# A change to a kernel

A Trainium2 kernel in raw Bass. Each change is traced through the code before it is run; then its result is given, and at the end why.

## The inputs

From the reference program:

~~~python
kernel_name = 'mk_xattn_ffn_d2_seqx_r8_369f1e'
~~~

The reference program's inputs, by name, type and shape:

~~~text
x: float32 [32, 64, 128]
ctx_1024: float32 [32, 64, 128]
mask_Bx1x1xS2_ff0: float32 [32, 1, 1, 64]
L0_xattn_w_q: float32 [128, 128]
L0_xattn_b_q: float32 [128]
L0_xattn_w_k: float32 [128, 128]
L0_xattn_b_k: float32 [128]
L0_xattn_w_v: float32 [128, 128]
L0_xattn_b_v: float32 [128]
L0_xattn_w_o: float32 [128, 128]
L0_xattn_b_o: float32 [128]
L0_ffn_shared_gate: float32 [128, 352]
L0_ffn_shared_up: float32 [128, 352]
L0_ffn_shared_down: float32 [352, 128]
L0_ffn_routed_gate: float32 [7, 128, 352]
L0_ffn_routed_up: float32 [7, 128, 352]
L0_ffn_routed_down: float32 [7, 352, 128]
L0_ffn_Wr: float32 [128, 7]
L0_ffn_routing_bias: float32 [7]
L1_xattn_tgt_bias: float32 [1, 1, 64, 64]
L1_xattn_src_wq: float32 [128, 128]
L1_xattn_src_bq: float32 [128]
L1_xattn_src_wk: float32 [128, 128]
L1_xattn_src_bk: float32 [128]
L1_xattn_src_wv: float32 [128, 128]
L1_xattn_src_bv: float32 [128]
L1_xattn_src_wo: float32 [128, 128]
L1_xattn_src_bo: float32 [128]
L1_xattn_tgt_wq: float32 [128, 128]
L1_xattn_tgt_bq: float32 [128]
L1_xattn_tgt_wk: float32 [128, 128]
L1_xattn_tgt_bk: float32 [128]
L1_xattn_tgt_wv: float32 [128, 128]
L1_xattn_tgt_bv: float32 [128]
L1_xattn_tgt_wo: float32 [128, 128]
L1_xattn_tgt_bo: float32 [128]
L1_xattn_lstm_w: float32 [384, 512]
L1_xattn_lstm_b: float32 [512]
L1_xattn_ffn_w1: float32 [128, 512]
L1_xattn_ffn_b1: float32 [512]
L1_xattn_ffn_w2: float32 [512, 128]
L1_xattn_ffn_b2: float32 [128]
L1_ffn_wg: float32 [128, 8]
L1_ffn_w1: float32 [8, 128, 512]
L1_ffn_b1: float32 [8, 512]
L1_ffn_w2: float32 [8, 512, 128]
L1_ffn_b2: float32 [8, 128]
~~~

## The kernel

This version passes the check below. Parts that the changes do not touch are left out, as marked.

~~~python
from contextlib import ExitStack
import concourse.bass as bass
import numpy as np
from concourse import mybir
F32 = mybir.dt.float32
U32 = mybir.dt.uint32
I32 = mybir.dt.int32
F32R = mybir.dt.float32r
ALU = mybir.AluOpType
ACT = mybir.ActivationFunctionType
AX = mybir.AxisListType
P = 128
D = 128
B, S = 32, 64
T = B * S
NT = T // P
H, DK = 16, 8
RG = 4
HR = H // RG
NC = H // 2
E0, HID = 8, 352
NR = E0 - 1
CH = [(0, 128), (128, 128), (256, 96)]
E1, DFF = 8, 512
NF = DFF // P
CAP = int(1.25 * T / E1)
SL = [(0, 128), (128, 128), (256, 64)]
NSLOT = E1 * CAP
NOWHERE = 65536.0
QSCALE = float(DK) ** -0.5
EPS = 1e-5
GRP = T // 512
WARM = 2
WARM_EXP = 4
BURST = 20
WARM_LSTM = 5
NU0, NU1 = NT, 2 * NT
C_BQ, C_BK, C_BV = [0, 3, 6], [1, 4, 7], [2, 5, 8]
C_BO1, C_BO2 = 9, 10
C_LB, C_F1, C_B1 = 11, 15, 19
N_COLS = C_B1 + E1 * NF
def wait(eng, sem, value):
    if isinstance(value, int) and value <= 0:
        return
    eng.wait_ge(sem, value)
def steps(eng, n, step):
    step(0, 0)
    step(1, 1)
    if n > 4:
        with eng.Fori(1, n // 2 - 1) as g:
            step(2 * g, 0)
            step(2 * g + 1, 1)
    step(n - 2, 0)
    step(n - 1, 1)
def build(nc, io, out):
    with ExitStack() as ctx:
        def sb(name, shape, dt=F32):
            return ctx.enter_context(nc.sbuf_tensor(name, shape, dt))
        def psum(name, shape):
            return ctx.enter_context(nc.psum_tensor(name, shape, F32))
        def sem(name):
            return ctx.enter_context(nc.semaphore(name))
        slots_in = nc.dram_tensor("slots_in", (NSLOT, D), F32, kind="Internal").ap()
        slots_out = nc.dram_tensor("slots_out", (NSLOT, D), F32, kind="Internal").ap()
        X = sb("X", [P, NT, D])
        xnT = sb("xnT", [P, T])
        G = sb("G", [P, S, 4 * B])
        big = G[:, :, :].rearrange("p t g -> p (t g)")
        hT = [big[:, i * 1536:(i + 1) * 1536].rearrange("p (c t) -> p c t", c=3) for i in range(2)]
        sg = [big[:, 3072 + i * 512:3584 + i * 512] for i in range(2)]
        F1T = [big[:, i * 2048:(i + 1) * 2048].rearrange("p (c t) -> p c t", c=4) for i in range(2)]
        XN = big[:, 4096:6144].rearrange("p (i d) -> p i d", i=NT)
        gath = big[:, 6144:8192].rearrange("p (i d) -> p i d", i=NT)
        ra, rbf = (big[:, 6144 + i * 1024:6144 + i * 1024 + NT * NR * NR].rearrange(
            "p (i e j) -> p i e j", i=NT, e=NR) for i in range(2))
        zeros = big[:, 0:NSLOT * D // P]
        warm = sb("warm", [P, 512], mybir.dt.bfloat16)
        xn = [sb("xn0", [P, 4, D]), big[:, 2560:3072].rearrange("p (t d) -> p t d", t=4)]
        st = sb("st", [P, NT, 6])
        mean = sb("mean", [P, NT])
        var = sb("var", [P, NT])
        guess = sb("guess", [P, NT], I32)
        rstd = sb("rstd", [P, NT])
        nw = sb("nw", [P, NT])
        kvs = [sb(f"kvs{i}", [P, P]) for i in range(2)]
        qT = [sb(f"qT{i}", [P, P]) for i in range(2)]
        kexp = [sb(f"kexp{i}", [P, HR, P]) for i in range(2)]
        vblk = [sb(f"vblk{i}", [P, NC, 2, 2, DK + 1]) for i in range(2)]
        sc = [sb(f"sc{i}", [P, H, S]) for i in range(2)]
        mx = [sb(f"mx{i}", [P, H]) for i in range(2)]
        PTs = [sb(f"PTs{i}", [P, NC, P]) for i in range(2)]
        rs = [sb(f"rs{i}", [P, H]) for i in range(2)]
        on = [sb(f"on{i}", [P, H, DK]) for i in range(2)]
        oT = [sb(f"oT{i}", [P, P]) for i in range(2)]
        xo = [sb(f"xo{i}", [P, D]) for i in range(2)]
        cT = sb("cT", [P, P])
        wat = sb("wat", [P, 12, D])
        wg = sb("wg", [P, E0, HID])
        wu = sb("wu", [P, E0, HID])
        wd = sb("wd", [P, E0, 3, D])
        lw = sb("lw", [P, 3, 4 * P])
        f1 = sb("f1", [P, 4 * P])
# ... lines 103 to 111 left out
        ident = sb("ident", [P, P])
        tri = sb("tri", [P, P])
        ones = sb("ones", [P, P])
        hm = sb("hm", [P, HR])
        small = sb("small", [P, NR * NR + 2 * E1])
        before = small[:, 0:NR * NR]
        rev = small[:, NR * NR:NR * NR + E1]
        ebase = small[:, NR * NR + E1:]
        lg = sb("lg", [P, NT, 8])
        r1 = sb("r1", [P, NT, 8])
        r2 = sb("r2", [P, NT, 8])
        r3 = sb("r3", [P, NT, 8])
        r4 = sb("r4", [P, NT, 8])
        r5 = sb("r5", [P, NT, 8])
        v1, v2, v3, v4, v5 = (sb(f"v{i}", [P, NT]) for i in range(1, 6))
        slot = sb("slot", [P, NT], U32)
        th = [sb(f"th{i}", [P, 4, B]) for i in range(2)]
        tc = [sb(f"tc{i}", [P, B]) for i in range(2)]
        c2 = [sb(f"c2{i}", [P, B]) for i in range(2)]
        la = [sb(f"la{i}", [P, B]) for i in range(2)]
        lb = [sb(f"lb{i}", [P, B]) for i in range(2)]
        h2 = [sb(f"h2{i}", [P, B]) for i in range(2)]
        with ExitStack() as parts_only:
            def part(name, n):
                return parts_only.enter_context(nc.sbuf_tensor(name, [P, n], F32R))
            xP = [part(f"xP{i}", T) for i in range(2)]
            wgP = [part(f"wgP{i}", E0 * HID) for i in range(2)]
            wuP = [part(f"wuP{i}", E0 * HID) for i in range(2)]
        Hall = sb("Hall", [P, B, S])
        xin = [sb(f"xin{i}", [P, 3, D]) for i in range(2)]
        xsT = [sb(f"xsT{i}", [P, CAP]) for i in range(2)]
        w1s = [sb(f"w1s{i}", [P, DFF]) for i in range(2)]
        w2s = [sb(f"w2s{i}", [P, NF, D]) for i in range(2)]
        hE = [sb(f"hE{i}", [P, NF, CAP]) for i in range(2)]
        yo = [sb(f"yo{i}", [P, 3, D]) for i in range(2)]
        SC = psum("SC", [P, RG, 512])
        PJ = psum("PJ", [P, 512])
        PT = psum("PT", [P, 2, 512])
        MI = psum("MI", [P, 512])
        TPB = [MI, PJ]
        names = """x_loaded consts_loaded attn_w_loaded moe0_w_loaded late_w_loaded zero_ready zero_stored
            prep_done prep_step
            ln_stats ln_newton ln_xn ln_transposed ln_evacuated logits_done logits_copied
            xn_kept x_split w_rounded w_split
            proj_done q_ready kexp_ready v_ready scores_done biased_done max_done soft_done exp_done
            pt_done pt_copied pv_done recip_done norm_done ot_done ot_copied wo_done xo_ready resid_done
            ct_ready g_done g_copied kv_copied bo_added b2_added
            route_one route_step sig_ready route_done
            gu_done silu_done h_done down_done acc_done
            gates_done tanh_done ab_done c_done tc_done h_ready h_kept
            f_done relu_done f2_done f_added
            gate_step gexp_ready onehot_ready count_done slots_ready scattered
            xin_transposed xin_copied e1_done e1_relu_a e1_relu_v e2_done y_ready
            gath_zero gathered combined out_stored""".split()
        s = {n: sem(n) for n in names}
        kv_loaded = [sem(f"kv_loaded{i}") for i in range(2)]
        xin_loaded = [sem(f"xin_loaded{i}") for i in range(2)]
        y_stored = [sem(f"y_stored{i}") for i in range(2)]
        N_CONST, N_ATTN, N_MOE, N_LATE = 9, 1, 5, 9
        block = ctx.enter_context(nc.Block())
        @block.sync
        def _(sp):
            sp.dma_start(X[:, :, :], io["x"].rearrange("(i p) d -> p i d", p=P)).then_inc(s["x_loaded"], 16)
            for dst, src in ((ident, "ident"), (cols, "cols"), (hm, "hm"), (small, "small"), (rows, "rows"),
                             (rb, "rb"), (tri, "tri"), (wr, "wr"), (wg1, "wg1")):
                sp.dma_start(dst[:].rearrange("p a b -> p (a b)") if len(dst.shape) == 3 else dst[:, :],
                             io[src]).then_inc(s["consts_loaded"], 16)
            sp.dma_start(wat[:, :, :], io["wat"]).then_inc(s["attn_w_loaded"], 16)
            def ctx_tile(i, p):
                sp.dma_start(kvs[p][:, :], io["ctxT"][:, bass.ds(i * P, P)]).then_inc(kv_loaded[p], 16)
            def load0(n, p):
                wait(sp, s["proj_done"], n - 1)
                ctx_tile(n, p)
            load0(0, 0)
            load0(1, 1)
            sp.dma_start(wg[:, :, :], io["wg"]).then_inc(s["moe0_w_loaded"], 16)
            sp.dma_start(wu[:, :, :], io["wu"]).then_inc(s["moe0_w_loaded"], 16)
            for c in range(2):
                sp.dma_start(wd[:, :, c, :], io["wd"][:, c * P:c * P + P, :].rearrange("e p d -> p e d")
                             ).then_inc(s["moe0_w_loaded"], 16)
            sp.dma_start(wd[0:96, :, 2, :], io["wd"][:, 256:352, :].rearrange("e p d -> p e d")
                         ).then_inc(s["moe0_w_loaded"], 16)
            with sp.Fori(1, NU0 // 2) as g:
                load0(2 * g, 0)
                load0(2 * g + 1, 1)
            for dst, src in ((lw[:, :, :], io["lw"]), (f1[:, :], io["f1"]),
                             (f2[:, :, :], io["f2"].rearrange("(c p) d -> p c d", p=P)),
                             (b2r[:, :, :], io["b2r"]),
                             (msk[0:64, :, :], io["msk"][0]), (msk[64:128, :, :], io["msk"][1]),
                             (tb[0:64, :], io["tb"]), (tb[64:128, :], io["tb"]), (ones[:, :], io["ones"])):
                sp.dma_start(dst, src).then_inc(s["late_w_loaded"], 16)
            sp.wait_ge(s["zero_ready"], 1)
            sp.dma_start(slots_in.rearrange("(p r) d -> p (r d)", p=P), zeros).then_inc(s["zero_stored"], 16)
            with sp.Fori(0, NT) as i:
                wait(sp, s["proj_done"], NU0 + 2 * i - 1)
                ctx_tile(i, 0)
            def store_expert(e, p):
                sp.wait_ge(s["y_ready"], e + 1)
                sp.dma_start(slots_out[bass.ds(e * CAP, 256), :].rearrange("(c p) d -> p c d", p=P),
                             yo[p][:, 0:2, :]).then_inc(y_stored[p], 16)
                sp.dma_start(slots_out[bass.ds(e * CAP + 256, 64), :], yo[p][0:64, 2, :]
                             ).then_inc(y_stored[p], 16)
            def load_expert(e, p):
                if not (isinstance(e, int) and e < 2):
                    store_expert(e - 2, p)
                wait(sp, s["e2_done"], e - 1)
                rows_e = slots_in[bass.ds(e * CAP, CAP), :]
                sp.dma_start(w1s[p][:, :], io["e1w1"][bass.ds(e * P, P), :]).then_inc(xin_loaded[p], 16)
                sp.dma_start(w2s[p][:, :, :], io["e1w2"][bass.ds(e * DFF, DFF), :].rearrange(
                    "(c p) d -> p c d", p=P)).then_inc(xin_loaded[p], 16)
                if isinstance(e, int) and e == 0:
                    sp.wait_ge(s["scattered"], 16 * NT)
                sp.dma_start(xin[p][:, 0:2, :], rows_e[0:256, :].rearrange("(c p) d -> p c d", p=P)
                             ).then_inc(xin_loaded[p], 16)
                sp.dma_start(xin[p][0:64, 2, :], rows_e[256:CAP, :]).then_inc(xin_loaded[p], 16)
            steps(sp, E1, load_expert)
            store_expert(E1 - 2, 0)
            store_expert(E1 - 1, 1)
            sp.wait_ge(s["combined"], NT)
            sp.dma_start(out.rearrange("(i p) d -> p i d", p=P), X[:, :, :]).then_inc(s["out_stored"], 16)
            sp.wait_ge(s["out_stored"], 16)
        @block.gpsimd
        def _(pool):
            k = [0]
            def link(ins):
                k[0] += 1
                ins.then_inc(s["prep_step"], 1)
                pool.wait_ge(s["prep_step"], k[0])
            pool.memset(zeros, 0.0).then_inc(s["zero_ready"], 1)
            for u in range(2):
                link(pool.memset(vblk[u][:, :, :, :, :], 0.0))
            for u in range(2):
                for h in range(2):
                    link(pool.memset(vblk[u][64 * h:64 * h + 64, :, :, h, DK:DK + 1], 1.0))
            link(pool.memset(warm[:, :], 0.0))
            link(pool.memset(c2[1][:, :], 0.0))
            pool.memset(h2[1][:, :], 0.0).then_inc(s["h_ready"], 1)
            pool.sem_inc(s["h_kept"], 2)
            pool.wait_ge(s["consts_loaded"], 16 * N_CONST)
            def scaled(ap, factor):
                link(pool.tensor_scalar(ap, ap, factor, None, ALU.mult))
# ... lines 253 to 262 left out
            pool.wait_ge(s["bo_added"], 1)
            pool.wait_ge(s["moe0_w_loaded"], 16 * N_MOE)
            def resid(n, p):
                pool.wait_ge(s["xo_ready"], n + 1)
                xt = X[:, bass.ds(n, 1), :].rearrange("p a d -> p (a d)")
                pool.tensor_tensor(xt, xo[p][:, :], xt, ALU.add).then_inc(s["resid_done"], 1)
            def resid2(e, _):
                for u, (w, parts) in enumerate(((wg, wgP), (wu, wuP))):
                    resid(2 * e + u, u)
                    src, hi, lo = w[:, bass.ds(e, 1), :].rearrange("p a k -> p (a k)"), *(
                        part[:, bass.ds(e * HID, HID)] for part in parts)
                    pool.tensor_copy(hi, src).then_inc(s["w_rounded"], 1)
                    pool.wait_ge(s["w_rounded"], 2 * e + u + 1)
                    pool.tensor_tensor(lo, src, hi, ALU.subtract).then_inc(s["w_split"], 1)
            pool.sem_inc(s["resid_done"], 2)
            steps(pool, NU0 // 2, resid2)
            for q in range(GRP):
                pool.wait_ge(s["ln_evacuated"], GRP + q + 1)
                pool.tensor_tensor(*(a[:, q * 512:q * 512 + 512] for a in (xP[1], xnT, xP[0])), ALU.subtract
                                   ).then_inc(s["x_split"], 1)
            pool.wait_ge(s["late_w_loaded"], 16 * N_LATE)
            scaled(lw[:, :, 0:P], 0.5)
            scaled(lw[:, :, 2 * P:4 * P], 0.5)
# ... lines 286 to 289 left out
            with pool.Fori(0, NT) as i:
                wait(pool, s["proj_done"], NU0 + 2 * i)
                pool.tensor_copy(kvs[1][:, :], xnT[:, bass.ds(i * P, P)]).then_inc(s["kv_copied"], 1)
            pool.tensor_tensor(X[:, :, :], X[:, :, :], rows[:, 1:2, :].broadcast_to([P, NT, D]), ALU.add
                               ).then_inc(s["b2_added"], 1)
            with pool.Fori(0, S // 2) as g:
                for u in range(2):
                    t = 2 * g + u
                    pool.wait_ge(s["h_ready"], t + 2)
                    pool.tensor_copy(Hall[:, :, bass.ds(t, 1)], h2[u][:, :].unsqueeze(2)).then_inc(s["h_kept"], 1)
            pool.wait_ge(s["f_added"], GRP)
            pool.memset(gath, 0.0).then_inc(s["gath_zero"], 1)
# ... lines 302 to 304 left out
            pool.wait_ge(s["slots_ready"], 1)
            pool.wait_ge(s["zero_stored"], 16)
            pool.wait_ge(s["xn_kept"], GRP)
            for i in range(NT):
                pool.indirect_dma_start(slots_in, bass.IndirectOffsetOnAxis(ap=slot[:, i:i + 1], axis=0),
                                        XN[:, i, :], None, bounds_check=NSLOT - 1, oob_is_err=False
                                        ).then_inc(s["scattered"], 16)
            pool.wait_ge(s["gath_zero"], 1)
            for u in range(2):
                pool.wait_ge(y_stored[u], 32 * E1 // 2)
            for i in range(NT):
                pool.indirect_dma_start(gath[:, i, :], None, slots_out,
# ... lines 317 to 320 left out
        def _(pe):
            pe.wait_ge(s["consts_loaded"], 16 * N_CONST)
            def ln_pass(r, w_logits):
                def logits(q):
                    pe.wait_ge(s["ln_evacuated"], r * GRP + q + 1)
                    wait(pe, s["logits_copied"], (r // 2) * GRP + q - 1)
                    for t in range(4):
                        i = 4 * q + t
                        last = pe.matmul(SC[:, q % 2, 8 * t:8 * t + 8], xnT[:, i * P:i * P + P], w_logits,
                                         start=True, stop=True)
                    last.then_inc(s["logits_done"], 1)
                for q in range(GRP):
                    pe.wait_ge(s["ln_xn"], r * GRP + q + 1)
                    wait(pe, s["ln_evacuated"], r * GRP + q - 1)
                    for t in range(4):
                        last = pe.transpose(TPB[q % 2][:, t * P:t * P + P], xn[q % 2][:, t, :], ident[:, :])
# ... lines 337 to 341 left out
            def proj(a, n, i, p):
# ... lines 343 to 350 left out
                else:
                    pe.wait_ge(s["kv_copied"], i + 1)
                wait(pe, s["v_ready"], n)
                if a == 2:
                    wait(pe, s["g_copied"], i - 1)
                keep_warm(PJ[:, :], WARM)
                xt = xnT[:, bass.ds(i * P, P)]
# ... lines 358 to 364 left out
            def keep_warm(bank, n):
                for _ in range(n):
                    pe.matmul(bank, warm[:, 0:P], warm[:, :], start=True, stop=True)
            def scores(n, p):
                pe.wait_ge(s["q_ready"], n + 1)
                pe.wait_ge(s["kexp_ready"], n + 1)
                wait(pe, s["soft_done"], n)
                for r in range(RG):
                    for b in range(2):
                        last = pe.matmul(SC[S * b:S * b + S, r, 0:HR * S], qT[p][32 * r:32 * r + 32, S * b:S * b + S],
                                         kexp[p][32 * r:32 * r + 32, :, S * b:S * b + S], start=True, stop=True)
                last.then_inc(s["scores_done"], 1)
            def probs_t(n, p):
                wait(pe, s["pt_copied"], n)
                keep_warm(PT[:, 0, :], WARM_EXP)
                pe.wait_ge(s["exp_done"], n + 1)
                for c in range(NC):
                    last = pe.transpose(PT[:, c // 4, (c % 4) * P:(c % 4) * P + P],
                                        sc[p][:, 2 * c:2 * c + 2, :], ident[:, :])
                last.then_inc(s["pt_done"], 1)
            def pv(n, p, last_wo):
                pe.wait_ge(s["pt_copied"], n + 1)
                pe.wait_ge(s["v_ready"], n + 1)
                last_wo()
                for c in range(NC):
                    for b in range(2):
                        last = pe.matmul(MI[S * b:S * b + S, 18 * c:18 * c + 18], PTs[p][:, c, S * b:S * b + S],
                                         vblk[p][:, c, b, :, :], start=True, stop=True)
                last.then_inc(s["pv_done"], 1)
            def out_t(n, p):
                pe.wait_ge(s["norm_done"], n + 1)
                pe.transpose(MI[:, 0:P], on[p][:, :, :], ident[:, :]).then_inc(s["ot_done"], 1)
            ln_pass(0, None)
            pe.wait_ge(s["attn_w_loaded"], 16 * N_ATTN)
            pe.wait_ge(s["prep_done"], 1)
            pe.wait_ge(s["ln_evacuated"], GRP)
            def known(v, *values):
                return isinstance(v, int) and v in values
            def out0(n, p):
                pe.wait_ge(s["ot_copied"], n + 1)
                pe.matmul(MI[:, 0:P], oT[p][:, :], wat[:, 3, :], start=True, stop=True).then_inc(s["wo_done"], 1)
            def step0(n, p):
                scores(n, p)
                if not known(n, 0, 1):
                    out_t(n - 2, p)
                if not known(n, NU0 - 1):
                    proj(0, n + 1, n + 1, 1 - p)
                if not known(n, 0, 1):
                    out0(n - 2, p)
                if not known(n, 0):
                    pv(n - 1, 1 - p, lambda: wait(pe, s["xo_ready"], n - 1))
                probs_t(n, p)
            proj(0, 0, 0, 0)
# ... lines 418 to 424 left out
            pe.wait_ge(s["ln_evacuated"], 2 * GRP)
            pe.wait_ge(s["moe0_w_loaded"], 16 * N_MOE)
            pe.wait_ge(s["logits_copied"], GRP)
            keep_warm(SC[:, 3, :], BURST)
            pe.wait_ge(s["w_split"], 2 * E0)
            pe.wait_ge(s["x_split"], GRP)
            with pe.Fori(0, GRP) as q:
                xq = [part[:, bass.ds(q * 512, 512)] for part in xP]
                def product(bank, parts, e, o, w):
                    pairs = ((0, 0), (0, 1), (1, 0))
                    for j, (a, b) in enumerate(pairs):
                        last = pe.matmul(bank, parts[a][:, e * HID + o:e * HID + o + w], xq[b], start=(j == 0), stop=(j == 2))
                    return last
                def down(e):
                    k = q * E0 + e
                    pe.wait_ge(s["h_done"], 3 * k + 3)
                    pe.wait_ge(s["acc_done"], k + 1)
                    for t in range(4):
                        for c, (_, w) in enumerate(CH):
                            last = pe.matmul(PT[:, e % 2, t * P:t * P + P], hT[e % 2][0:w, c, t * P:t * P + P],
                                             wd[0:w, e, c, :], start=(c == 0), stop=(c == 2))
                    last.then_inc(s["down_done"], 1)
                for e in range(E0):
                    for c, (o, w) in enumerate(CH):
                        a = 3 * e + c
                        pe.wait_ge(s["h_done"], q * 3 * E0 + a - 1) if a >= 2 else (
                            pe.wait_ge(s["acc_done"], q * E0 + 2))
                        product(SC[0:w, a % 2, :], wgP, e, o, w)
                        product(SC[0:w, 2 + a % 2, :], wuP, e, o, w).then_inc(s["gu_done"], 1)
                    if e:
                        down(e - 1)
# ... lines 456 to 458 left out
            def out1(i):
                pe.wait_ge(s["ot_copied"], NU0 + 2 * i + 2)
                pe.matmul(MI[:, 0:P], wat[:, 7, :], oT[0][:, :], start=True, stop=False)
                pe.matmul(MI[:, 0:P], wat[:, 11, :], oT[1][:, :], start=False, stop=True
                          ).then_inc(s["wo_done"], 1)
            def gates(i, n_proj):
                pe.wait_ge(s["ct_ready"], i + 1)
                pe.wait_ge(s["v_ready"], n_proj)
                xt = xnT[:, bass.ds(i * P, P)]
                for g in range(4):
                    pe.matmul(PJ[:, g * P:g * P + P], lw[:, 0, g * P:g * P + P], xt, start=True, stop=False)
                    last = pe.matmul(PJ[:, g * P:g * P + P], lw[:, 1, g * P:g * P + P], cT[:, :],
                                     start=False, stop=True)
                last.then_inc(s["g_done"], 1)
            def step1(i):
# ... lines 474 to 488 left out
                if not known(i, 0):
                    out1(i - 1)
                pv(n, 0, lambda: wait(pe, s["ct_ready"], i))
                probs_t(n + 1, 1)
            pe.wait_ge(s["ln_evacuated"], 3 * GRP)
# ... lines 494 to 509 left out
            with pe.Fori(0, S // 2) as g:
                for u in range(2):
                    t = 2 * g + u
                    pe.wait_ge(s["tanh_done"], t + 1)
                    pe.matmul(SC[:, u, 0:4 * B], ident[:, :], G[:, bass.ds(t, 1), :], start=True, stop=False)
                    keep_warm(SC[:, 2, :], WARM_LSTM)
                    pe.wait_ge(s["h_ready"], t + 1)
                    for k in range(4):
                        last = pe.matmul(SC[:, u, k * B:k * B + B], lw[:, 2, k * P:k * P + P], h2[1 - u][:, :],
                                         start=False, stop=(k == 3))
                    last.then_inc(s["gates_done"], 1)
            pe.wait_ge(s["h_kept"], S + 2)
            for q in range(GRP):
                hq = Hall[:, 8 * q:8 * q + 8, :]
                wait(pe, s["relu_done"], 4 * q)
                for c in range(4):
                    pe.matmul(SC[:, c, :], f1[:, c * P:c * P + P], hq, start=True, stop=True
                              ).then_inc(s["f_done"], 1)
                pe.wait_ge(s["relu_done"], 4 * q + 4)
                wait(pe, s["f_added"], q - 1)
                for t in range(4):
                    for c in range(4):
                        last = pe.matmul(PT[:, q % 2, t * P:t * P + P], F1T[q % 2][:, c, t * P:t * P + P],
                                         f2[:, c, :], start=(c == 0), stop=(c == 3))
                last.then_inc(s["f2_done"], 1)
            ln_pass(3, wg1[:, :])
            pe.wait_ge(s["onehot_ready"], 1)
            pe.wait_ge(s["ln_evacuated"], 4 * GRP)
            hot = r3[:, :, :].rearrange("p i e -> p (i e)")
            pe.matmul(PJ[:, 0:P], tri[:, :], hot, start=True, stop=True)
            pe.matmul(MI[:, 0:P], ones[:, :], hot, start=True, stop=True).then_inc(s["count_done"], 1)
            def expert_in(e, p):
                pe.wait_ge(xin_loaded[p], 64 * (e // 2 + 1) if isinstance(e, int) else 32 * (e - p) + 64)
                wait(pe, s["xin_copied"], e - 1)
                for c, (o, w) in enumerate(SL):
                    last = pe.transpose(PT[:, p, o:o + w], xin[p][0:w, c, :], ident[0:w, 0:w])
                last.then_inc(s["xin_transposed"], 1)
            def expert_mid(e, p):
                pe.wait_ge(s["xin_copied"], e + 1)
                for c in range(NF):
                    if c % 2 == 0:
                        wait(pe, s["e1_relu_a"], 2 * e - 1 + c // 2)
                    else:
                        wait(pe, s["e1_relu_v"], 2 * e - 1 + c // 2)
                    pe.matmul(SC[:, c, 0:CAP], w1s[p][:, c * P:c * P + P], xsT[p][:, :], start=True, stop=True
                              ).then_inc(s["e1_done"], 1)
            def expert_out(e, p):
                pe.wait_ge(s["e1_relu_a"], 2 * e + 2)
                pe.wait_ge(s["e1_relu_v"], 2 * e + 2)
                wait(pe, s["y_ready"], e - 1)
                for t, (o, w) in enumerate(SL):
                    for c in range(NF):
                        last = pe.matmul(TPB[p][0:w, t * P:t * P + P], hE[p][:, c, o:o + w], w2s[p][:, c, :],
                                         start=(c == 0), stop=(c == NF - 1))
                last.then_inc(s["e2_done"], 1)
            def expert(e, p):
                expert_mid(e, p)
                if not (isinstance(e, int) and e == E1 - 1):
                    expert_in(e + 1, 1 - p)
                expert_out(e, p)
            pe.wait_ge(s["slots_ready"], 1)
            with pe.Fori(0, 4) as _:
                keep_warm(SC[:, 3, :], BURST)
            expert_in(0, 0)
            steps(pe, E1, expert)
        @block.scalar
        def _(act):
            act.wait_ge(s["prep_done"], 1)
            def ln_pass(r):
                for q in range(GRP):
                    act.wait_ge(s["ln_transposed"], r * GRP + q + 1)
                    if r == 1:
                        act.activation(xP[0][:, q * 512:q * 512 + 512], TPB[q % 2][:, :], ACT.Copy)
                    act.activation(xnT[:, q * 512:q * 512 + 512], TPB[q % 2][:, :], ACT.Copy
                                   ).then_inc(s["ln_evacuated"], 1)
            def q_copy(a, n, p):
                act.wait_ge(s["proj_done"], n + 1)
                act.activation(qT[p][:, :], PJ[:, 0:P], ACT.Identity, bias=cols[:, C_BQ[a]:C_BQ[a] + 1],
                               scale=QSCALE).then_inc(s["q_ready"], 1)
            def exp(n, p):
                act.wait_ge(s["soft_done"], n + 1)
                act.activation(sc[p][:, :, :], sc[p][:, :, :], ACT.Exp).then_inc(s["exp_done"], 1)
            def pt_copy(n, p):
                act.wait_ge(s["pt_done"], n + 1)
                for h in range(2):
                    last = act.activation(PTs[p][:, 4 * h:4 * h + 4, :], PT[:, h, :].rearrange("p (c t) -> p c t", c=4),
                                          ACT.Copy)
                last.then_inc(s["pt_copied"], 1)
            def ot_copy(a, n, p):
                act.wait_ge(s["ot_done"], n + 1)
                act.activation(oT[p][:, :], MI[:, 0:P], ACT.Identity, bias=cols[:, C_BV[a]:C_BV[a] + 1]
                               ).then_inc(s["ot_copied"], 1)
            ln_pass(0)
            def known(v, *values):
                return isinstance(v, int) and v in values
            def xo_copy(n, p):
                act.wait_ge(s["wo_done"], n + 1)
                act.wait_ge(s["resid_done"], n + 1)
                act.activation(xo[p][:, :], MI[:, 0:P], ACT.Copy).then_inc(s["xo_ready"], 1)
            def step0(n, p):
                if not known(n, 0, 1):
                    ot_copy(0, n - 2, p)
                if not known(n, NU0 - 1):
                    q_copy(0, n + 1, 1 - p)
                if not known(n, 0, 1):
                    xo_copy(n - 2, p)
                exp(n, p)
                pt_copy(n, p)
# ... lines 618 to 626 left out
            with act.Fori(0, GRP) as q:
                for e in range(E0):
                    for c, (_, w) in enumerate(CH):
                        a = 3 * e + c
                        act.wait_ge(s["gu_done"], q * 3 * E0 + a + 1)
                        act.activation(sg[a % 2][0:w, :], SC[0:w, a % 2, :], ACT.Silu).then_inc(s["silu_done"], 1)
            ln_pass(2)
            def ct_copy(i):
                act.wait_ge(s["wo_done"], NU0 + i + 1)
                wait(act, s["g_done"], i)
                act.activation(cT[:, :], MI[:, 0:P], ACT.Identity, bias=cols[:, C_BO1:C_BO1 + 1]
                               ).then_inc(s["ct_ready"], 1)
            def g_copy(i):
                act.wait_ge(s["g_done"], i + 1)
                src = PJ[:, :].rearrange("p (g b t) -> p g b t", g=4, b=2)
                dst = G[:, :, :].rearrange("p t (g b) -> p g b t", g=4)[:, :, bass.ds(2 * i, 2), :]
                for g in range(4):
                    last = act.activation(dst[:, g, :, :], src[:, g, :, :], ACT.Identity,
                                          bias=cols[:, C_LB + g:C_LB + g + 1])
                last.then_inc(s["g_copied"], 1)
# ... lines 647 to 675 left out
            with act.Fori(0, S // 2) as g:
                for u in range(2):
                    t = 2 * g + u
                    act.wait_ge(s["gates_done"], t + 1)
                    act.activation(th[u][:, :, :], SC[:, u, 0:4 * B].rearrange("p (g b) -> p g b", g=4), ACT.Tanh
                                   ).then_inc(s["tanh_done"], 1)
                    act.wait_ge(s["c_done"], t + 1)
                    act.activation(tc[u][:, :], c2[u][:, :], ACT.Tanh, scale=0.5).then_inc(s["tc_done"], 1)
            for q in range(GRP):
                wait(act, s["f2_done"], q - 1)
                for c in range(4):
                    act.wait_ge(s["f_done"], 4 * q + c + 1)
                    act.activation(F1T[q % 2][:, c, :], SC[:, c, :], ACT.Relu, bias=cols[:, C_F1 + c:C_F1 + c + 1]
                                   ).then_inc(s["relu_done"], 1)
            ln_pass(3)
            act.wait_ge(s["gate_step"], 2)
            act.activation(r1[:, :, :], r1[:, :, :], ACT.Exp).then_inc(s["gexp_ready"], 1)
            def xin_copy(e, p):
                act.wait_ge(s["xin_transposed"], e + 1)
                act.activation(xsT[p][:, :], PT[:, p, 0:CAP], ACT.Copy).then_inc(s["xin_copied"], 1)
            def expert(e, p):
                wait(act, s["e2_done"], e - 1)
                for c in (0, 2):
                    act.wait_ge(s["e1_done"], NF * e + c + 1)
                    act.activation(hE[p][:, c, :], SC[:, c, 0:CAP], ACT.Relu,
                                   bias=cols[:, bass.ds(C_B1 + NF * e + c, 1)]).then_inc(s["e1_relu_a"], 1)
                if not (isinstance(e, int) and e == E1 - 1):
                    xin_copy(e + 1, 1 - p)
            xin_copy(0, 0)
            steps(act, E1, expert)
        @block.vector
        def _(dve):
            dve.wait_ge(s["x_loaded"], 16)
            newton = [0]
            def rsqrt():
                def link(ins):
                    newton[0] += 1
                    ins.then_inc(s["ln_newton"], 1)
                    dve.wait_ge(s["ln_newton"], newton[0])
                link(dve.tensor_tensor(mean[:, :], st[:, :, 1], st[:, :, 4], ALU.add))
                link(dve.tensor_scalar(mean[:, :], mean[:, :], 0.5, None, ALU.mult))
                link(dve.tensor_tensor(nw[:, :], st[:, :, 1], st[:, :, 4], ALU.subtract))
                link(dve.scalar_tensor_tensor(nw[:, :], nw[:, :], 0.25, nw[:, :], ALU.mult, ALU.mult))
                link(dve.tensor_tensor(var[:, :], st[:, :, 2], st[:, :, 5], ALU.add))
                link(dve.scalar_tensor_tensor(var[:, :], var[:, :], 1.0 / D, nw[:, :], ALU.mult, ALU.add))
                link(dve.tensor_scalar(var[:, :], var[:, :], EPS, None, ALU.add))
                link(dve.tensor_scalar(guess[:, :], var[:, :].bitcast(I32), 1, None, ALU.logical_shift_right))
                link(dve.tensor_scalar(rstd[:, :].bitcast(I32), guess[:, :], -1.0, float(0x5F3759DF), ALU.mult, ALU.add))
# ... lines 724 to 727 left out
            def ln_pass(r, copy_logits):
                def stats(i, p):
                    dve.bn_stats(st[:, bass.ds(i, 1), :].rearrange("p a d -> p (a d)"),
                                 X[:, bass.ds(i, 1), :].rearrange("p a d -> p (a d)")).then_inc(s["ln_stats"], 1)
                steps(dve, NT, stats)
                dve.wait_ge(s["ln_stats"], (r + 1) * NT)
                rsqrt()
                def logits(q):
                    dve.wait_ge(s["logits_done"], (r // 2) * GRP + q + 1)
                    dve.tensor_copy(lg[:, 4 * q:4 * q + 4, :],
                                    SC[:, q % 2, 0:32].rearrange("p (i e) -> p i e", i=4)
                                    ).then_inc(s["logits_copied"], 1)
                for q in range(GRP):
                    wait(dve, s["ln_transposed"], r * GRP + q - 1)
                    if r == 3:
                        wait(dve, s["xn_kept"], q - 1)
                    for t in range(4):
                        i = 4 * q + t
# ... lines 746 to 753 left out
            def front(a, n, p):
                dve.wait_ge(s["q_ready"], n + 1)
                wait(dve, s["scores_done"], n - 1)
                k_in = PJ[:, P:2 * P].unsqueeze(1).broadcast_to([P, HR, P])
                alone = hm[:, :].unsqueeze(2).broadcast_to([P, HR, P])
                dve.scalar_tensor_tensor(kexp[p][:, :, :], k_in, cols[:, C_BK[a]:C_BK[a] + 1], alone, ALU.add, ALU.mult
                ).then_inc(s["kexp_ready"], 1)
                wait(dve, s["pv_done"], n - 1)
                for h in range(2):
                    src = PJ[64 * h:64 * h + 64, 2 * P:4 * P].rearrange("p (b c h d) -> p c b h d", b=2, c=NC, h=2)
                    last = dve.tensor_copy(vblk[p][64 * h:64 * h + 64, :, :, h, 0:DK], src[:, :, :, h, :])
                last.then_inc(s["v_ready"], 1)
            def soft(a, n, p, bias):
# ... lines 767 to 769 left out
                t4 = t.rearrange("p (r j) k -> p r j k", r=RG)
                wait(dve, s["pt_done"], n - 1)
                if a == 0:
                    dve.tensor_reduce(mx[p][:, :].rearrange("p (r j) -> p r j", r=RG), ps, AX.X, ALU.max
# ... lines 774 to 785 left out
            def norm(n, p):
                dve.wait_ge(s["pv_done"], n + 1)
                o = MI[:, 0:18 * NC].rearrange("p (h d) -> p h d", h=H)
                dve.reciprocal(rs[p][:, :].unsqueeze(2), o[:, :, DK:DK + 1]).then_inc(s["recip_done"], 1)
                dve.wait_ge(s["recip_done"], n + 1)
                wait(dve, s["ot_done"], n - 1)
                dve.tensor_tensor(on[p][:, :, :], o[:, :, 0:DK], rs[p][:, :].unsqueeze(2).broadcast_to([P, H, DK]),
                                  ALU.mult).then_inc(s["norm_done"], 1)
# ... lines 794 to 796 left out
            def step0(n, p):
                soft(0, n, p, None)
                if not (isinstance(n, int) and n == NU0 - 1):
                    front(0, n + 1, 1 - p)
                if not (isinstance(n, int) and n == 0):
                    norm(n - 1, 1 - p)
# ... lines 803 to 839 left out
            dve.wait_ge(s["route_step"], 9)
            dve.wait_ge(s["zero_stored"], 16)
            dve.sem_inc(s["acc_done"], 2)
            with dve.Fori(0, GRP) as q:
                def acc(e):
# ... lines 845 to 847 left out
                    if e == 0:
                        x4 = X[:, bass.ds(4 * q, 4), :].rearrange("p a d -> p (a d)")
                        dve.tensor_tensor(x4, PT[:, e % 2, :], x4, ALU.add).then_inc(s["acc_done"], 1)
                        return
                    for t in range(4):
# ... lines 853 to 856 left out
                for e in range(E0):
                    for c, (_, w) in enumerate(CH):
                        a = 3 * e + c
                        dve.wait_ge(s["silu_done"], q * 3 * E0 + a + 1)
                        dve.tensor_tensor(hT[e % 2][0:w, c, :], SC[0:w, 2 + a % 2, :], sg[a % 2][0:w, :], ALU.mult
                                          ).then_inc(s["h_done"], 1)
                    if e:
                        acc(e - 1)
                acc(E0 - 1)
            dve.wait_ge(s["acc_done"], GRP * E0 + 2)
            ln_pass(2, False)
            dve.wait_ge(s["late_w_loaded"], 16 * N_LATE)
            def step1(i, _):
                n = NU0 + 2 * i
                first, final = (isinstance(i, int) and i == k for k in (0, NT - 1))
                soft(1, n, 0, msk[:, bass.ds(i, 1), :])
                front(2, n + 1, 1)
                if not first:
                    norm(n - 1, 1)
                soft(2, n + 1, 1, tb[:, :].unsqueeze(1))
                if not final:
                    front(1, n + 2, 0)
                norm(n, 0)
# ... lines 880 to 900 left out
            for q in range(GRP):
                dve.wait_ge(s["f2_done"], q + 1)
                x4 = X[:, 4 * q:4 * q + 4, :].rearrange("p a d -> p (a d)")
                dve.tensor_tensor(x4, PT[:, q % 2, :], x4, ALU.add).then_inc(s["f_added"], 1)
            dve.wait_ge(s["f_added"], GRP)
            ln_pass(3, True)
            k = [0]
            def link(ins):
                k[0] += 1
                ins.then_inc(s["gate_step"], 1)
                dve.wait_ge(s["gate_step"], k[0])
            def wide(v):
                return v[:, :].unsqueeze(2).broadcast_to([P, NT, E1])
# ... lines 914 to 937 left out
            link(dve.tensor_reduce(v2[:, :], r5[:, :, :], AX.X, ALU.add))
            link(dve.tensor_tensor(r4[:, :, :], r3[:, :, :], ebase.unsqueeze(1).broadcast_to([P, NT, E1]), ALU.mult))
            link(dve.tensor_reduce(v3[:, :], r4[:, :, :], AX.X, ALU.add))
            link(dve.tensor_scalar(v4[:, :], v2[:, :], CAP - 0.5, None, ALU.is_lt))
            link(dve.tensor_tensor(v3[:, :], v3[:, :], v2[:, :], ALU.add))
            link(dve.scalar_tensor_tensor(v3[:, :], v3[:, :], -NOWHERE, v4[:, :], ALU.add, ALU.mult))
            link(dve.tensor_scalar(v3[:, :], v3[:, :], NOWHERE, None, ALU.add))
            link(dve.tensor_tensor(v5[:, :], v1[:, :], v4[:, :], ALU.mult))
            dve.tensor_copy(slot[:, :], v3[:, :]).then_inc(s["slots_ready"], 1)
            def expert(e, p):
                wait(dve, s["e2_done"], e - 1)
                for c in (1, 3):
                    dve.wait_ge(s["e1_done"], NF * e + c + 1)
                    dve.tensor_scalar(hE[p][:, c, :], SC[:, c, 0:CAP], cols[:, bass.ds(C_B1 + NF * e + c, 1)], 0.0,
                                      ALU.add, ALU.max).then_inc(s["e1_relu_v"], 1)
                dve.wait_ge(s["e2_done"], e + 1)
                wait(dve, y_stored[p], 32 * (e // 2) if isinstance(e, int) else 16 * (e - p))
                bias = b2r[:, bass.ds(e, 1), :]
                dve.tensor_tensor(yo[p][:, 0:2, :], TPB[p][:, 0:2 * P].rearrange("p (c d) -> p c d", c=2),
                                  bias.broadcast_to([P, 2, D]), ALU.add)
                dve.tensor_tensor(yo[p][0:64, 2:3, :], TPB[p][0:64, 2 * P:3 * P].unsqueeze(1), bias[0:64, :, :],
                                  ALU.add).then_inc(s["y_ready"], 1)
            steps(dve, E1, expert)
            dve.wait_ge(s["gathered"], 16 * NT)
            for i in range(NT):
                dve.scalar_tensor_tensor(X[:, i, :], gath[:, i, :], v5[:, i:i + 1], X[:, i, :], ALU.mult, ALU.add
                                         ).then_inc(s["combined"], 1)
def kernel(**inputs):
    import numpy as _np
    import concourse.bacc as _bacc
    from concourse import mybir as _mybir
    from concourse.bass_utils import run_bass_kernel_spmd as _run
    a = {k: _np.asarray(v) for k, v in inputs.items()}
    f = _np.float32
    io = {}
    io["x"] = a["x"].reshape(T, D)
    io["ctxT"] = a["ctx_1024"].reshape(T, D).T
    io["wat"] = _np.stack(
        [a["L0_xattn_w_q"].T, a["L0_xattn_w_k"].T, a["L0_xattn_w_v"].T, a["L0_xattn_w_o"].T]
        + [a[f"L1_xattn_{m}_w{n}"] for m in ("src", "tgt") for n in "qkvo"], axis=1)
    io["wg"] = _np.concatenate([a["L0_ffn_shared_gate"][None], a["L0_ffn_routed_gate"]]).transpose(1, 0, 2)
# ... lines 979 to 984 left out
    io["wg1"] = a["L1_ffn_wg"]
    io["e1w1"] = a["L1_ffn_w1"].reshape(E1 * D, DFF)
    io["e1w2"] = a["L1_ffn_w2"].reshape(E1 * DFF, D)
    io["cols"] = _np.concatenate(
# ... lines 989 to 1010 left out
    for name, arr in io.items():
        arr = _np.ascontiguousarray(arr)
        arrays[f"in_{name}"] = arr
        aps[name] = nc.dram_tensor(f"in_{name}", arr.shape, _mybir.dt.from_np(arr.dtype), kind="ExternalInput").ap()
    out = nc.dram_tensor("out_dram", (T, D), F32, kind="ExternalOutput").ap()
# ... lines 1016 to 1019 left out
~~~

## The check

Each version is built for the chip and then run in the instruction-level simulator with its race detector on. The run must end, and the outputs must be finite and agree with the reference within bounds. A version can fail by a data race, a semaphore race, a deadlock, NaN or inf, wrong values, a read of memory that it has not written, or a refusal by the build. The simulator fills memory that was never written with NaN and refuses most reads of bytes that still belong to an earlier tile. The race detector takes semaphore waits and drains, with what follows from them, as order. Queue order serves between TensorE's matmuls and transposes, except in the row-tile case below; on another engine it does not order a compute instruction's write after an earlier compute instruction's read, whatever the distance. It also counts as data races, when nothing orders them, two engines on one PSUM bank and 32-partition quadrant, reads included; two matmuls from different row tiles of one tiling mode into one bank and quadrant; and two Pool instructions in which different Q7 cores both read or both write the same 16 partitions, the cores being counted from each operand's start partition. A wait on an engine's compute instruction covers its earlier compute instructions. Most reads of SBUF or PSUM bytes last written under another tensor's name are refused, padding included.

## Change 1, to the kernel above

~~~diff
--- before.py
+++ after.py
@@ -73,6 +73,7 @@
         gath = big[:, 6144:8192].rearrange("p (i d) -> p i d", i=NT)
         ra, rbf = (big[:, 6144 + i * 1024:6144 + i * 1024 + NT * NR * NR].rearrange(
             "p (i e j) -> p i e j", i=NT, e=NR) for i in range(2))
+        xin = [big[:, i * 384:(i + 1) * 384].rearrange("p (c d) -> p c d", c=3) for i in range(E1)]
         zeros = big[:, 0:NSLOT * D // P]
         warm = sb("warm", [P, 512], mybir.dt.bfloat16)
         xn = [sb("xn0", [P, 4, D]), big[:, 2560:3072].rearrange("p (t d) -> p t d", t=4)]
@@ -138,10 +139,9 @@
             wgP = [part(f"wgP{i}", E0 * HID) for i in range(2)]
             wuP = [part(f"wuP{i}", E0 * HID) for i in range(2)]
         Hall = sb("Hall", [P, B, S])
-        xin = [sb(f"xin{i}", [P, 3, D]) for i in range(2)]
         xsT = [sb(f"xsT{i}", [P, CAP]) for i in range(2)]
-        w1s = [sb(f"w1s{i}", [P, DFF]) for i in range(2)]
-        w2s = [sb(f"w2s{i}", [P, NF, D]) for i in range(2)]
+        w1s = sb("w1s", [P, E1, DFF])
+        w2s = sb("w2s", [P, E1, NF, D])
         hE = [sb(f"hE{i}", [P, NF, CAP]) for i in range(2)]
         yo = [sb(f"yo{i}", [P, 3, D]) for i in range(2)]
         SC = psum("SC", [P, RG, 512])
@@ -149,7 +149,7 @@
         PT = psum("PT", [P, 2, 512])
         MI = psum("MI", [P, 512])
         TPB = [MI, PJ]
-        names = """x_loaded consts_loaded attn_w_loaded moe0_w_loaded late_w_loaded zero_ready zero_stored
+        names = """x_loaded consts_loaded expert_w_loaded attn_w_loaded moe0_w_loaded late_w_loaded zero_ready zero_stored
             prep_done prep_step
             ln_stats ln_newton ln_xn ln_transposed ln_evacuated logits_done logits_copied
             xn_kept x_split w_rounded w_split
@@ -165,7 +165,7 @@
             gath_zero gathered combined out_stored""".split()
         s = {n: sem(n) for n in names}
         kv_loaded = [sem(f"kv_loaded{i}") for i in range(2)]
-        xin_loaded = [sem(f"xin_loaded{i}") for i in range(2)]
+        xin_loaded = [sem(f"xin_loaded{i}") for i in range(E1)]
         y_stored = [sem(f"y_stored{i}") for i in range(2)]
         N_CONST, N_ATTN, N_MOE, N_LATE = 9, 1, 5, 9
         block = ctx.enter_context(nc.Block())
@@ -202,31 +202,36 @@
                 sp.dma_start(dst, src).then_inc(s["late_w_loaded"], 16)
             sp.wait_ge(s["zero_ready"], 1)
             sp.dma_start(slots_in.rearrange("(p r) d -> p (r d)", p=P), zeros).then_inc(s["zero_stored"], 16)
-            with sp.Fori(0, NT) as i:
+            def ctx_again(i):
                 wait(sp, s["proj_done"], NU0 + 2 * i - 1)
                 ctx_tile(i, 0)
-            def store_expert(e, p):
+            def expert_weights(e):
+                sp.dma_start(w1s[:, bass.ds(e, 1), :].rearrange("p a f -> p (a f)"),
+                             io["e1w1"][bass.ds(e * P, P), :]).then_inc(s["expert_w_loaded"], 16)
+                sp.dma_start(w2s[:, bass.ds(e, 1), :, :].rearrange("p a c d -> p (a c) d"),
+                             io["e1w2"][bass.ds(e * DFF, DFF), :].rearrange("(c p) d -> p c d", p=P)
+                             ).then_inc(s["expert_w_loaded"], 16)
+            ctx_again(0)
+            sp.wait_ge(s["gu_done"], GRP * 3 * E0)
+            expert_weights(0)
+            with sp.Fori(1, E1) as e:
+                ctx_again(2 * e - 1)
+                expert_weights(e)
+                ctx_again(2 * e)
+            ctx_again(NT - 1)
+            sp.wait_ge(s["scattered"], 16 * NT)
+            for e in range(E1):
+                rows_e = slots_in[e * CAP:(e + 1) * CAP, :]
+                sp.dma_start(xin[e][:, 0:2, :], rows_e[0:256, :].rearrange("(c p) d -> p c d", p=P)
+                             ).then_inc(xin_loaded[e], 16)
+                sp.dma_start(xin[e][0:64, 2, :], rows_e[256:CAP, :]).then_inc(xin_loaded[e], 16)
+            for e in range(E1):
+                p = e % 2
                 sp.wait_ge(s["y_ready"], e + 1)
-                sp.dma_start(slots_out[bass.ds(e * CAP, 256), :].rearrange("(c p) d -> p c d", p=P),
+                sp.dma_start(slots_out[e * CAP:e * CAP + 256, :].rearrange("(c p) d -> p c d", p=P),
                              yo[p][:, 0:2, :]).then_inc(y_stored[p], 16)
-                sp.dma_start(slots_out[bass.ds(e * CAP + 256, 64), :], yo[p][0:64, 2, :]
+                sp.dma_start(slots_out[e * CAP + 256:(e + 1) * CAP, :], yo[p][0:64, 2, :]
                              ).then_inc(y_stored[p], 16)
-            def load_expert(e, p):
-                if not (isinstance(e, int) and e < 2):
-                    store_expert(e - 2, p)
-                wait(sp, s["e2_done"], e - 1)
-                rows_e = slots_in[bass.ds(e * CAP, CAP), :]
-                sp.dma_start(w1s[p][:, :], io["e1w1"][bass.ds(e * P, P), :]).then_inc(xin_loaded[p], 16)
-                sp.dma_start(w2s[p][:, :, :], io["e1w2"][bass.ds(e * DFF, DFF), :].rearrange(
-                    "(c p) d -> p c d", p=P)).then_inc(xin_loaded[p], 16)
-                if isinstance(e, int) and e == 0:
-                    sp.wait_ge(s["scattered"], 16 * NT)
-                sp.dma_start(xin[p][:, 0:2, :], rows_e[0:256, :].rearrange("(c p) d -> p c d", p=P)
-                             ).then_inc(xin_loaded[p], 16)
-                sp.dma_start(xin[p][0:64, 2, :], rows_e[256:CAP, :]).then_inc(xin_loaded[p], 16)
-            steps(sp, E1, load_expert)
-            store_expert(E1 - 2, 0)
-            store_expert(E1 - 1, 1)
             sp.wait_ge(s["combined"], NT)
             sp.dma_start(out.rearrange("(i p) d -> p i d", p=P), X[:, :, :]).then_inc(s["out_stored"], 16)
             sp.wait_ge(s["out_stored"], 16)
@@ -539,10 +544,10 @@
             pe.matmul(PJ[:, 0:P], tri[:, :], hot, start=True, stop=True)
             pe.matmul(MI[:, 0:P], ones[:, :], hot, start=True, stop=True).then_inc(s["count_done"], 1)
             def expert_in(e, p):
-                pe.wait_ge(xin_loaded[p], 64 * (e // 2 + 1) if isinstance(e, int) else 32 * (e - p) + 64)
+                pe.wait_ge(xin_loaded[e], 32)
                 wait(pe, s["xin_copied"], e - 1)
                 for c, (o, w) in enumerate(SL):
-                    last = pe.transpose(PT[:, p, o:o + w], xin[p][0:w, c, :], ident[0:w, 0:w])
+                    last = pe.transpose(PT[:, p, o:o + w], xin[e][0:w, c, :], ident[0:w, 0:w])
                 last.then_inc(s["xin_transposed"], 1)
             def expert_mid(e, p):
                 pe.wait_ge(s["xin_copied"], e + 1)
@@ -551,7 +556,7 @@
                         wait(pe, s["e1_relu_a"], 2 * e - 1 + c // 2)
                     else:
                         wait(pe, s["e1_relu_v"], 2 * e - 1 + c // 2)
-                    pe.matmul(SC[:, c, 0:CAP], w1s[p][:, c * P:c * P + P], xsT[p][:, :], start=True, stop=True
+                    pe.matmul(SC[:, c, 0:CAP], w1s[:, e, c * P:c * P + P], xsT[p][:, :], start=True, stop=True
                               ).then_inc(s["e1_done"], 1)
             def expert_out(e, p):
                 pe.wait_ge(s["e1_relu_a"], 2 * e + 2)
@@ -559,7 +564,7 @@
                 wait(pe, s["y_ready"], e - 1)
                 for t, (o, w) in enumerate(SL):
                     for c in range(NF):
-                        last = pe.matmul(TPB[p][0:w, t * P:t * P + P], hE[p][:, c, o:o + w], w2s[p][:, c, :],
+                        last = pe.matmul(TPB[p][0:w, t * P:t * P + P], hE[p][:, c, o:o + w], w2s[:, e, c, :],
                                          start=(c == 0), stop=(c == NF - 1))
                 last.then_inc(s["e2_done"], 1)
             def expert(e, p):
@@ -570,8 +575,10 @@
             pe.wait_ge(s["slots_ready"], 1)
             with pe.Fori(0, 4) as _:
                 keep_warm(SC[:, 3, :], BURST)
+            pe.wait_ge(s["expert_w_loaded"], 2 * 16 * E1)
             expert_in(0, 0)
-            steps(pe, E1, expert)
+            for e in range(E1):
+                expert(e, e % 2)
         @block.scalar
         def _(act):
             act.wait_ge(s["prep_done"], 1)
@@ -702,7 +709,8 @@
                 if not (isinstance(e, int) and e == E1 - 1):
                     xin_copy(e + 1, 1 - p)
             xin_copy(0, 0)
-            steps(act, E1, expert)
+            for e in range(E1):
+                expert(e, e % 2)
         @block.vector
         def _(dve):
             dve.wait_ge(s["x_loaded"], 16)
@@ -957,7 +965,8 @@
                                   bias.broadcast_to([P, 2, D]), ALU.add)
                 dve.tensor_tensor(yo[p][0:64, 2:3, :], TPB[p][0:64, 2 * P:3 * P].unsqueeze(1), bias[0:64, :, :],
                                   ALU.add).then_inc(s["y_ready"], 1)
-            steps(dve, E1, expert)
+            for e in range(E1):
+                expert(e, e % 2)
             dve.wait_ge(s["gathered"], 16 * NT)
             for i in range(NT):
                 dve.scalar_tensor_tensor(X[:, i, :], gath[:, i, :], v5[:, i:i + 1], X[:, i, :], ALU.mult, ALU.add
~~~

### Trace

1. The diff, hunk by hunk.
 - `xin` becomes eight views of `big` (tensor `G`): elements 384i to 384i+384, 0:3072 in all.
 - The old `xin` tensors go. `w1s` becomes `[P, E1, DFF]` and `w2s` `[P, E1, NF, D]`, both after the `parts_only` scope.
 - New semaphore `expert_w_loaded`; `xin_loaded` grows from 2 to 8.
 - SP: the 16 context loads are split around a `gu_done` wait and interleaved with weight loads; then `scattered`, all `xin` loads, all stores.
 - PE: `xin_loaded[e] >= 32`, operands indexed by `e`, a wait for all weights, a Python loop.
 - ACT and DVE: `steps` becomes a Python loop.

2. Space. The scoped parts hold xP 2 x 8192 = 16384 bytes, wgP 2 x 11264 = 22528 and wuP 22528, 61440 in all. The tensors after the scope are Hall 8192, xsT 2560, w1s 16384, w2s 16384, hE 10240 and yo 3072, 56832 in all. The new set is smaller than the freed scope, so the peak stays where the parts put it. The build has room.

3. Can a weight load overwrite parts still in use? The weights lie over bytes of `xP`, `wgP` and `wuP` on a stack layout.
 - Readers: `product` in the PE loop, whose wuP product increments `gu_done`. There are GRP*E0*3 = 4*8*3 = 96 increments, and SP waits for `GRP * 3 * E0` = 96 before `expert_weights(0)`. The Trainium skill's TensorE page says matmuls complete in program order, so the wgP product is covered too.
 - Writers: Pool's `w_split` (16) and `x_split` (4) are waited on by PE before its loop, and Pool's reads of `hi` and `xP[0]` are those same instructions. ACT's write of `xP[0]` precedes its `xnT` copy, whose `ln_evacuated` PE awaits at 2*GRP.
 All of it reaches SP through the last `gu_done`. The overlap is ordered.

4. Are all context tiles still loaded once, at the right time? `ctx_again(0)` waits for proj_done 15, so projection 14, the last layer-0 user of `kvs[0]`, is finished. The loop gives e=1: tiles 1 and 2, waits 17 and 19; e=4: tiles 7 and 8, waits 29 and 31; e=7: tiles 13 and 14, waits 41 and 43. Then tile 15 waits for 45. With the old formula 16+2i-1, i=1 gives 17, i=8 gives 31 and i=15 gives 45, so values and order match. `kv_loaded[0]` gets the same increments, each load starting only after the preceding tile's consumer.

5. Could SP's wait on `gu_done` block something that PE needs first? Before it SP has issued constants, attention weights, MoE weights, late weights, the zero store and tile 0. DVE's wait on `zero_stored` before the MoE is met by a DMA issued earlier. The printed MoE waits name only other compute engines and `moe0_w_loaded`. Tile 1 is needed only in layer 1, after the MoE. No cycle appears.

6. Weight addressing. `w1s[:, bass.ds(e, 1), :]` flattened gives [128, 512], matching rows e*128 to e*128+128 of `e1w1`. `w2s[:, bass.ds(e,1), :, :]` as `p (a c) d` gives [128, 4, 128], contiguous since a=1, against the `(c p) d` source of 512 rows. Dim 0 remains the partition on the SBUF side, as the skill's DMA page requires. Experts 0 through 7 are all written: one call outside the loop and seven inside. Sixteen DMAs raise `expert_w_loaded` to 256; PE waits for `2 * 16 * E1` = 256, the full total, so no partial count is used and the loads in flight together are harmless.

7. Which earlier uses of `big` 0:3072 can meet the `xin` loads? These are `zeros` 0:2560, `hT`, `G` gates, `F1T` 0:4096, and `xn[1]` at 2560:3072, which overlaps `xin[6]` (2304:2688) and `xin[7]` (2688:3072).
 - SP waits for `scattered` 256. Pool issues the scatters after `slots_ready`, `zero_stored` and `xn_kept >= GRP`.
 - `slots_ready` comes from DVE at the end of its gate chain, after `ln_pass(3)`. PE issues `count_done` after the ln_pass transposes and FFN matmuls. DVE's wait for it lies among the omitted lines, though ranks cannot be computed without those counts. Separately, pass 3 has `copy_logits` true, and the printed `logits` helper waits for `logits_done`. PE's logits for q wait for `ln_evacuated`, which follows ACT's wait on the transposes of q, so reads of `xn[1]` at q=3 finish before the gate input exists.
 - The maker of `XN` reads `xn` as well, and Pool's `xn_kept` wait covers it.
 - `F1T` reads end at `f2_done` 4, on which DVE waits before `f_added`.
 The chain closes each old use before the first `xin` write.

8. Do the `xin` writes strike live neighbours? They end at 3072; `XN` starts at 4096 and `gath` at 6144. The scatters still read `XN` and the later gathers write 6144 upward. Disjoint. `slots_in` is read only after every scatter reached its full count, and the zero store precedes the scatters through Pool's wait.

9. Are all `xin` bytes that PE reads written under that name? Columns c=0,1 are loaded over 128 partitions; c=2 over 0:64. `SL` reads w = 128, 128, 64, so partitions 64:128 of c=2 are untouched. Both writer and reader are the `G` tensor. Each `xin_loaded[e]` gets exactly two DMAs, 32, and PE waits for 32.

10. Removed reuse waits. The old `e2_done` wait before loading protected two-slot weights and `xin`; every expert now has its own slots, so nothing is overwritten. `xsT`, `hE` and `PT` keep two slots: `xin_copied`, `e2_done` and the relu waits remain. For e=1, c=0, PE waits `e1_relu_a >= 1`, the release of SC bank 0 by expert 0; for e=7, c=3, `e1_relu_v >= 14`.

11. Stores. SP waits `y_ready` e+1, then stores from `yo[e%2]`. DVE at e=2 waits `y_stored[0] >= 32`, met by store 0, which needs only y_ready 1; at e=7 it waits `y_stored[1] >= 96`, stores 1, 3 and 5. Total per parity is 128, which Pool awaits as `32 * E1 // 2` = 128. SP issued all eight input loads earlier without waiting on expert compute, so no circle forms. Sizes 256 and 64 rows match `CAP` = 320.

12. Semaphores: 83 names plus 2 + 8 + 2 is 95, below the 256 on the core, of which some are reserved. Unrolled integer indices satisfy `bass.ds(e, 1)` and the `isinstance` guards, so expert 7 skips `expert_in(8)` and `xin_copy(8)`.

13. Weighing: no fault was found. The riskiest access is the early weight load over the freed parts, closed by `sp.wait_ge(s["gu_done"], GRP * 3 * E0)`. The next is `xin[6]` and `xin[7]` over `xn[1]`, closed by `sp.wait_ge(s["scattered"], 16 * NT)` with Pool's waits behind it. The remaining doubt is in omitted lines. The forecast is a pass.

Verdict before the run: it passes the check (chance of passing: 88 in 100).

### Result

The version passed the check. It also gave the right result on a Trainium2 chip.

## Why change 1 passed

A near version was refused by the build:

~~~text
AssertionError: ran out of SBUF while allocating tensor hE1 (dt.float32[128, 4, 320]); need 5120B, have 1696B (base=227648, top=229344)
  line 1025, in kernel: build(nc, aps, out)
  line 145, in build: hE = [sb(f"hE{i}", [P, NF, CAP]) for i in range(2)]
  line 58, in sb: return ctx.enter_context(nc.sbuf_tensor(name, shape, dt))
~~~

From that version to this one:

~~~diff
--- before.py
+++ after.py
@@ -74,4 +74,5 @@
         ra, rbf = (big[:, 6144 + i * 1024:6144 + i * 1024 + NT * NR * NR].rearrange(
             "p (i e j) -> p i e j", i=NT, e=NR) for i in range(2))
+        xin = [big[:, i * 384:(i + 1) * 384].rearrange("p (c d) -> p c d", c=3) for i in range(E1)]
         zeros = big[:, 0:NSLOT * D // P]
         warm = sb("warm", [P, 512], mybir.dt.bfloat16)
@@ -139,5 +140,4 @@
             wuP = [part(f"wuP{i}", E0 * HID) for i in range(2)]
         Hall = sb("Hall", [P, B, S])
-        xin = [sb(f"xin{i}", [P, 3, D]) for i in range(E1)]
         xsT = [sb(f"xsT{i}", [P, CAP]) for i in range(2)]
         w1s = sb("w1s", [P, E1, DFF])
~~~

Moving eight `xin` buffers into `big` saves space but puts them over old data. `xin[6]` (2304:2688) and `xin[7]` (2688:3072) overlap `xn[1]` (2560:3072). `sp.wait_ge(s["scattered"], 16 * NT)` keeps the loads after Pool's `slots_ready`, `zero_stored` and `xn_kept` waits. The loads end at 3072, below `XN` and `gath`.

The weight loads reuse space freed by `parts_only`. `sp.wait_ge(s["gu_done"], GRP * 3 * E0)` waits for all 96 gate/up steps, the last readers of those bytes. The Trainium skill's TensorE page says matmuls complete in program order.

The near version shows what the line defining `xin` in `big` prevents. As tensors, eight `xin` cost 12288 bytes per partition. With `Hall` 8192, `xsT` 2560, `w1s` 16384, `w2s` 16384 and `hE0` 5120, they reach the message's base 227648 from 166720, leaving 1696 for the 5120 of `hE1`. Without them the post-scope set is 56832 bytes and ends at 223552. The parts' peak is 166720 + 61440 = 228160, under 229344. The space limit is the message's; the ordering comes from the code. The variants without these waits are not run.

The trace in hindsight. The forecast was right. Steps 2, 3 and 7 decided it: the space count, the `gu_done` count of 96 and the `scattered` chain.

Step 8 is false in "The scatters still read `XN`": SP has waited for `scattered` 256, so all 16 scatters are finished before any `xin` load. The ranges are disjoint as well.

Step 2's 61440 and 56832 recount correctly, and "The build has room" follows without a base: the kernel above was already built with the same 61440 bytes of parts, and the new set is smaller. The message supplies the base, 166720, by subtraction. Step 7 relied partly on omitted lines for the wait on `count_done` and the calls of `logits`; the pass settles that nothing there broke in the simulated run. The 83 names and 95 semaphores of step 12 recount correctly.

To carry over. When per-expert buffers replace two rotating slots, add up the post-scope tensors against the SBUF limit, and for each buffer laid over older data find the wait that follows the last old reader.
